# A change to a kernel

A Trainium2 kernel in raw Bass. Each change is traced through the code before it is run; then its result is given, and at the end why.

## The inputs

From the reference program:

~~~python
kernel_name = 'mk_gnn_resnorm_d4_gnn_r32_f0b73e'
~~~

The reference program's inputs, by name, type and shape:

~~~text
x: float32 [3125, 128]
src: int32 [100000]
dst: int32 [100000]
edge_attr_32: float32 [100000, 32]
edge_type_9: int32 [100000]
edge_weight: float32 [100000]
L0_gnn_W1: float32 [128, 128]
L0_gnn_b1: float32 [128]
L0_gnn_W2: float32 [128, 128]
L0_gnn_b2: float32 [128]
L1_gnn_Wq: float32 [128, 128]
L1_gnn_bq: float32 [128]
L1_gnn_Wk: float32 [128, 128]
L1_gnn_bk: float32 [128]
L1_gnn_Wv: float32 [128, 128]
L1_gnn_bv: float32 [128]
L1_gnn_We: float32 [32, 128]
L1_gnn_Wskip: float32 [128, 128]
L1_gnn_bskip: float32 [128]
L1_gnn_W1: float32 [128, 128]
L1_gnn_b1: float32 [128]
L1_gnn_W2: float32 [128, 128]
L1_gnn_b2: float32 [128]
L3_gnn_weights: float32 [3, 18, 128, 128]
L3_gnn_biases: float32 [3, 18, 128]
~~~

## The kernel

This version passes the check below. Parts that the changes do not touch are left out, as marked.

~~~python
from contextlib import ExitStack
import numpy as np
import concourse.bass as bass
from concourse import mybir
ALU = mybir.AluOpType
ACT = mybir.ActivationFunctionType
F32 = mybir.dt.float32
I32 = mybir.dt.int32
U16 = mybir.dt.uint16
BF16 = mybir.dt.bfloat16
AX = mybir.AxisListType
P = 128
D = 128
N = 3125
E = 100000
BLOCKS = -(-N // P)
ROWS = BLOCKS * P
TILES = -(-E // P)
EDGES = TILES * P
PAD_NODE = ROWS - 1
CHUNK = 5
# ... lines 22 to 24 left out
GROUP = 8
SLOTS = 64
RING = SLOTS // GROUP
ROUNDS = -(-PAIRS // (2 * GROUP))
PAIRS_PAD = ROUNDS * 2 * GROUP
PAIR_BLOCKS = -(-PAIRS_PAD // P)
PAIR_COLS = PAIR_BLOCKS * P
HEADS = 4
HEAD = D // HEADS
EDGE_DIM = 32
AW = D + HEADS
RELATIONS = 9
# ... lines 37 to 40 left out
REC = 4
# ... lines 42 to 44 left out
REGIONS = 4
# ... lines 46 to 48 left out
W_WAYS = 4
# ... lines 50 to 54 left out
SCAT = 17
# ... lines 56 to 59 left out
BANK = 512
# ... lines 61 to 71 left out
    def sb(self, name, shape, dt=F32):
        return self.stack.enter_context(self.nc.sbuf_tensor(name, shape, dt))
    def sem(self, name):
        s = self.nc.alloc_semaphore(name)
        Memory.spent.append(s)
        return s
class Chain:
    def __init__(self, eng, sem, start=0):
        self.eng, self.sem, self.start, self.n = eng, sem, start, 0
    def __call__(self, ins):
        self.n += 1
        ins.then_inc(self.sem, 1)
        self.eng.wait_ge(self.sem, self.start + self.n)
# ... lines 85 to 95 left out
        filled, loaded, placed = m.sem("filled"), m.sem("loaded"), m.sem("placed")
        consts, packed, counted, summed, flagged = (m.sem(n) for n in (
            "consts", "packed", "counted", "fall_sum", "flagged"))
        order, moved = m.sem("rec_order"), S["attr_moved"]
        blank, raw_in, in_place, turned, kept = m.sem("w_blank"), m.sem("raw_in"), S["w_in_place"], m.sem("w_turned"), m.sem("w_kept")
        listed, located = m.sem("listed"), m.sem("located")
        full = E // TILES
        rest = E - full * TILES
        even = full - full % 16
        nrest = N - (BLOCKS - 1) * P
        rec = S["rec"]
# ... lines 107 to 192 left out
            link(dve.tensor_copy(flag_f[:, :], S["ps"][0:1, 0:1]))
# ... lines 194 to 213 left out
        ones = m.sb(name + "_one", [P, TILES])
        rank = m.sb(name + "_rank", [P, TILES])
        at = m.sb(name + "_at", [P, TILES])
# ... lines 217 to 219 left out
        first = m.sb(name + "_first", [P, 1])
        ranked, prefixed, order, again = (m.sem(name + n) for n in ("_ranked", "_prefixed", "_order", "_again"))
# ... lines 222 to 241 left out
                step(dve.tensor_tensor(first[:, :], S["ps"][:, 0:1], total[:, :], ALU.add))
                step(dve.tensor_tensor(total[:, :], S["ps"][:, 1:2], total[:, :], ALU.add))
# ... lines 244 to 257 left out
def scatter_records(nc, S, name, target, attr_from=None, attr_to=None):
    with ExitStack() as stack:
        m = Memory(nc, stack)
        place = m.sb(name + "_place", [P, 2 * SCAT], I32)
# ... lines 262 to 265 left out
        fetched = [m.sem(f"{name}_fetched{h}") for h in range(2)]
# ... lines 267 to 270 left out
        def _(pool):
            def one_round(i, again):
                for h in range(2):
# ... lines 274 to 276 left out
                    pool.tensor_copy(place[:, h * SCAT:(h + 1) * SCAT],
                                     S["pos"][:, bass.ds(i * (2 * SCAT) + h * SCAT, SCAT)]).then_inc(copied[h], 1)
                    pool.tensor_copy(carry[:, h * SCAT * REC:(h + 1) * SCAT * REC],
                                     S["rec"][:, bass.ds(i * (2 * SCAT * REC) + h * SCAT * REC, SCAT * REC)]).then_inc(copied[h], 1)
                    pool.wait_ge(copied[h], i * 2 + 2)
                    pool.nop(nofuse=True)
                    if attr_from is not None:
                        pool.wait_ge(fetched[h], i * 16 + 16)
                        pool.nop(nofuse=True)
                    for j in range(h * SCAT, (h + 1) * SCAT):
                        pool.indirect_dma_start(
                            out=target, out_offset=bass.IndirectOffsetOnAxis(ap=place[:, j:j + 1], axis=0),
                            in_=carry[:, j * REC:(j + 1) * REC], in_offset=None).then_inc(sent[h], 16)
                        if attr_from is not None:
                            pool.indirect_dma_start(
                                out=attr_to, out_offset=bass.IndirectOffsetOnAxis(ap=place[:, j:j + 1], axis=0),
                                in_=feats[:, j * EDGE_DIM:(j + 1) * EDGE_DIM], in_offset=None).then_inc(sent[h], 16)
# ... lines 294 to 298 left out
        if attr_from is not None:
# ... lines 300 to 304 left out
            def _(sp):
                sp.wait_ge(aside, 16)
                whole = attr_from.rearrange("(p c) d -> p c d", p=P)
                def one_round(i, again):
                    for h in range(2):
                        if again:
                            sp.wait_ge(sent[h], i * per)
                        sp.dma_start(feats[:, h * SCAT * EDGE_DIM:(h + 1) * SCAT * EDGE_DIM].rearrange("p (c d) -> p c d", d=EDGE_DIM),
                                     whole[:, bass.ds(i * (2 * SCAT) + h * SCAT, SCAT), :]).then_inc(fetched[h], 16)
# ... lines 314 to 316 left out
def reload_records(nc, S, dram):
    with ExitStack() as stack:
        moved = Memory(nc, stack).sem("back_moved")
        block = stack.enter_context(nc.Block())
        @block.sync
# ... lines 322 to 329 stand in the diff
    return first, first + RECORD_PARTS[stage]
class Stair:
    def __init__(self, m, S, name, per, pair_blocks, outputs, stored=False):
        self.name, self.per, self.blocks, self.outputs, self.stored = name, per, pair_blocks, outputs, stored
        self.windows = per != P
        self.cols = pair_blocks * P
        self.steps_of = 2 * pair_blocks + SPLIT_BLOCKS if self.windows else 3 * pair_blocks
        self.rows = m.sb(name + "_rows", [P, pair_blocks, P * REC])
        self.fields = self.rows[:, :, :].rearrange("p b (e r) -> p b e r", r=REC)
        self.nodes = m.sb(name + "_nodes", [P, self.cols]) if stored else None
        self.high_i = m.sb(name + "_highi", [P, self.cols], I32) if self.windows else None
        self.high = m.sb(name + "_high", [P, self.cols]) if self.windows else None
        self.climb = m.sb(name + "_climb", [P, TILES])
        self.pair = m.sb(name + "_pair", [P, pair_blocks])
        self.limit = m.sb(name + "_limit", [P, pair_blocks])
        self.count = m.sb(name + "_count", [P, pair_blocks + SPLIT_BLOCKS])
        self.tile = m.sb(name + "_tile", [P, pair_blocks])
        self.tile_i = S["dst_tile"] if name == "dst" else m.sb(name + "_tilei", [P, pair_blocks], I32)
        self.blk = m.sb(name + "_blk", [P, pair_blocks])
        self.base = m.sb(name + "_base", [P, pair_blocks])
        self.held = m.sb(name + "_held", [P, pair_blocks])
        self.held_i = m.sb(name + "_heldi", [P, pair_blocks + SPLIT_BLOCKS], I32)
        self.part_i = m.sb(name + "_parti", [P, pair_blocks], I32)
        self.split = m.sb(name + "_split", [P, SPLIT_BLOCKS]) if self.windows else None
        self.columns = m.sb(name + "_columns", [P, self.steps_of])
        self.turned_columns = m.sb(name + "_rowsteps", [self.steps_of, P], I32)
def index_stage(nc, S, dram, tag, node_field, records, specs, send=None):
    with ExitStack() as stack:
# ... lines 358 to 360 left out
        wide = m.sb(tag + "_wide", [P, 2, widest])
        below = m.sb(tag + "_below", [P, TILES])
        ready, spread, tiled, stepped, flipped, listed = (m.sem(tag + n) for n in (
            "_iota", "_spread", "_tiled", "_stepped", "_flipped", "_listed"))
        got = [m.sem(f"{tag}_got{k}") for k in range(len(stairs))]
        order, built, turned, kept, filed, saved = (m.sem(tag + n) for n in (
            "_order", "_built", "_turned", "_kept", "_filed", "_saved"))
        outputs = [(s, array, what) for s in stairs for array, what in s.outputs]
# ... lines 369 to 373 left out
        def _(pool):
            for s in stairs:
                pool.iota(s.climb[:, :], pattern=[[s.per, TILES]], base=0, channel_multiplier=0,
                          allow_small_or_imprecise_dtypes=True).then_inc(ready, 1)
                pool.iota(s.limit[:, :], pattern=[[s.per * P, s.blocks]], base=s.per, channel_multiplier=s.per,
                          allow_small_or_imprecise_dtypes=True).then_inc(ready, 1)
                pool.iota(s.pair[:, :], pattern=[[P, s.blocks]], base=0, channel_multiplier=1,
                          allow_small_or_imprecise_dtypes=True).then_inc(ready, 1)
                if s.windows:
                    pool.iota(s.split[:, :], pattern=[[CHUNK_W * P, SPLIT_BLOCKS]], base=CHUNK_W, channel_multiplier=CHUNK_W,
                              allow_small_or_imprecise_dtypes=True).then_inc(ready, 1)
            whole = records.rearrange("(t e) r -> t (e r)", e=P)
            for k, s in enumerate(stairs):
                pool.wait_ge(tiled, k + 1)
                pool.nop(nofuse=True)
                for c in range(s.blocks):
                    pool.indirect_dma_start(out=s.rows[:, c, :], out_offset=None, in_=whole,
                                            in_offset=bass.IndirectOffsetOnAxis(ap=s.tile_i[:, c:c + 1], axis=0)).then_inc(got[k], 16)
# ... lines 392 to 418 left out
                        link(dve.tensor_scalar(below[:, :], S["ps"][:, 0:TILES], s.held[:, c:c + 1], 0.0, ALU.is_lt, ALU.add,
                                               accum_out=s.count[:, blocks + c:blocks + c + 1]))
                link(dve.tensor_tensor(s.climb[:, :], s.climb[:, :], S["ps"][:, 0:TILES], ALU.add))
# ... lines 422 to 457 left out
                dve.tensor_copy(s.turned_columns[:, :], S["ps"][0:s.steps_of, (3 + 4 * k) * BANK:(3 + 4 * k) * BANK + P]).then_inc(listed, 1)
# ... lines 459 to 526 left out
        ones = m.sb("sb_ones", [ROWS3, TILES])
        column = m.sb("sb_column", [ROWS3, TILES])
        through = m.sb("sb_through", [ROWS3, TILES])
        first = m.sb("sb_first", [ROWS3, 1])
        before = m.sb("sb_before", [ROWS3, 1])
        base_i = m.sb("sb_basei", [ROWS3, TILES], I32)
        digits = m.sb("sb_digits", [ROWS3, TILES], BF16)
        place = m.sb("sb_place", [P, TILES])
        order, ready, marked, added, asked, told, split, spread, ranked, chose = (m.sem("sb_" + n) for n in (
            "order", "ready", "marked", "added", "asked", "told", "split", "spread", "ranked", "chose"))
        moved, fetched = m.sem("sb_moved"), m.sem("sb_fetched")
        rv = S["rec"][:, :].rearrange("p (c r) -> p c r", r=REC)
        ps = S["ps"]
# ... lines 540 to 557 left out
                dve.tensor_scalar_mul(digit_of[lo:lo + 32, :], S["ident"][lo:lo + 32, lo:lo + BLOCKS], value).then_inc(ready, 1)
# ... lines 559 to 623 left out
        pool.indirect_dma_start(out=dram["rec_by_src"], out_offset=bass.IndirectOffsetOnAxis(ap=S["pos"][:, c:c + 1], axis=0),
                                in_=S["rec"][:, c * REC:(c + 1) * REC], in_offset=None).then_inc(S["sent"], 16)
def send_records(pool, S, dram, stage):
    first, last = part_of(stage)
    send_some(pool, S, dram, first, last)
    if last == TILES:
        pool.wait_ge(S["sent"], 16 * TILES)
# ... lines 631 to 643 left out
        evicted, saved = ([m.sem(f"ln_{n}{r}") for r in range(REGIONS)] for n in ("evicted", "saved"))
        ps, steps = S["ps"], S["win_steps"]
# ... lines 646 to 730 left out
def linked_sum(nc, S, dram, tag, which, weights=None, biases=None):
    WAYS = 4
# ... lines 733 to 738 left out
        ps, half = S["ps"], ROWS // 2
# ... lines 740 to 793 left out
def load_columns(nc, S, eng, name, table, start):
    base = table * PAIR_COLS
    limits = [(BLOCKS - 1) * AW, (BLOCKS - 1) * D, (SLOTS - 1) * D]
    _, values = nc.values_load_multi_w_load_instructions(
# ... lines 798 to 800 left out
def gather_sum(nc, S, dram, tag, name, table, index, fresh=True, back=False):
    width, WAYS = D, 4
# ... lines 803 to 805 left out
    with ExitStack() as stack:
        m = Memory(nc, stack)
        got = m.sb(tag + "_got", [P, SLOTS * D])
        hot = m.sb(tag + "_hot", [P, WAYS, GROUP, P])
        landed = [m.sem(f"{tag}_landed{q}") for q in range(RING)]
        summed, heated = ([m.sem(f"{tag}_{n}{q}") for q in range(WAYS)] for n in ("summed", "hot"))
        cleared, numbered = m.sem(tag + "_cleared"), m.sem(tag + "_numbered")
        loc, ps = S[name + "_loc"], S["ps"]
        iota = ps[:, 7 * BANK:7 * BANK + P]
        area = ps[:, 7 * BANK + P:7 * BANK + P + PIECE]
        if back:
# ... lines 817 to 844 stand in the diff
                    pool.nop(nofuse=True)
                for c in range(g * GROUP, min((g + 1) * GROUP, TILES)):
                    pool.indirect_dma_start(out=got[:, (c % SLOTS) * D:(c % SLOTS + 1) * D], out_offset=None, in_=table,
                                            in_offset=bass.IndirectOffsetOnAxis(ap=index[:, c:c + 1], axis=0)).then_inc(landed[g % RING], 16)
        @block.vector
        def _(dve):
            if fresh:
                dve.memset(ps[:, 0:BLOCKS * D], 0.0).then_inc(cleared, 1)
            dve.tensor_copy(iota[:, :], S["col"][:, :]).then_inc(numbered, 1)
            dve.wait_ge(numbered, 1)
            def compare(q, start):
                dve.tensor_tensor(hot[:, q], iota[:, :].unsqueeze(1).to_broadcast([P, GROUP, P]),
                                  loc[:, bass.ds(start, GROUP)].unsqueeze(2).to_broadcast([P, GROUP, P]), ALU.is_equal).then_inc(heated[q], 1)
            def bias(b):
                if b >= 2:
                    dve.wait_ge(saved[b % 2], 16 * (b // 2))
                for k in range(PIECES):
# ... lines 862 to 867 stand in the diff
                    dve.wait_ge(summed[q], i + 1)
# ... lines 869 to 874 stand in the diff
                        dve.wait_ge(summed[k % WAYS], i * (RING // WAYS) + (k // WAYS + 1))
                        compare(k % WAYS, start_of(i, k))
                for k in range(REST):
                    dve.wait_ge(summed[k % WAYS], (WHOLE * RING + k) // WAYS + 1)
                    compare(k % WAYS, start_of(WHOLE, k))
        @block.tensor
        def _(pe):
# ... lines 882 to 885 left out
            def landed_group(i, k, lands, pairs=GROUP):
                q = k % WAYS
                columns = load_columns(nc, S, mybir.EngineType.PE, name, 1, start_of(i, k))
                slots = load_columns(nc, S, mybir.EngineType.PE, name, 2, start_of(i, k))
                pe.wait_ge(heated[q], i * (RING // WAYS) + (k // WAYS + 1))
                if lands:
                    pe.wait_ge(landed[k], i * (16 * GROUP) + 16 * lands)
                for j in range(pairs):
                    last = pe.matmul(ps[:, bass.ds(columns[j], width)], hot[:, q, j, :], got[:, bass.ds(slots[j], width)],
# ... lines 895 to 897 left out
                return max(0, min(GROUP, TILES - n * GROUP))
            def rows_of(b, n):
                pe.wait_ge(heated[n % WAYS], n // WAYS + 1)
                for k in range(PIECES):
                    if b or k:
# ... lines 903 to 914 stand in the diff
                        landed_group(i, k, GROUP)
                for n in range(WHOLE * RING, GROUPS):
                    landed_group(WHOLE, n - WHOLE * RING, lands_in(n), size(n))
            for q in range(WAYS):
                pe.wait_ge(summed[q], GROUPS // WAYS + (q < GROUPS % WAYS) + 1)
def layer_norm(dve, link, S, rooted, root_of, t, out_of):
    for b in range(CHUNK):
        last = dve.bn_stats(S["stats"][:, b, :], t[:, b * D:(b + 1) * D])
    link(last)
    dve.nop(nofuse=True)
    for b in range(CHUNK):
        last = dve.bn_aggr(S["moments"][:, b, :], S["stats"][:, b, :])
# ... lines 927 to 931 left out
        last = dve.tensor_scalar(out_of(b), t[:, b * D:(b + 1) * D], S["moments"][:, b, 0:1],
                                 S["rstd"][:, b:b + 1], ALU.subtract, ALU.mult)
# ... lines 934 to 936 left out
def mlp_layer(nc, S, dram, tag, first):
    with ExitStack() as stack:
# ... lines 939 to 949 left out
        averaged, turned, kept, hidden, active, product, biased, gelued, rooted, order, normed = (
            m.sem(f"{tag}_{n}") for n in ("averaged", "turned", "kept", "hidden", "active", "product", "biased",
                                          "gelued", "rooted", "order", "normed"))
        ps, half = S["ps"], CW // 2
# ... lines 954 to 962 left out
        def _(dve):
            link = Chain(dve, order)
            def average(c):
# ... lines 966 to 972 left out
                dve.tensor_tensor(mixed(c).rearrange("p (b d) -> p b d", d=D), sums[:, :, 0:D],
                                  den[:, :, :].to_broadcast([P, CHUNK, D]), ALU.mult).then_inc(averaged, 1)
# ... lines 975 to 1037 left out
    WAYS, WIDE = 4, 4
# ... lines 1039 to 1048 left out
        cleared, summed, turned, kept, hidden, active, product, biased, gelued, varied, rooted, order, normed = (
            m.sem("f_" + n) for n in ("cleared", "summed", "turned", "kept", "hidden", "active", "product", "biased",
                                      "gelued", "varied", "rooted", "order", "normed"))
        ps, half = S["ps"], ROWS // 2
# ... lines 1053 to 1172 left out
        kv = m.sb("qkv_kv", [P, 2, CHUNK, 2 * D])
        turned, kept, product, split, drained = (m.sem("qkv_" + n) for n in ("turned", "kept", "product", "split", "drained"))
        saved = [m.sem(f"qkv_saved{k}") for k in range(2)]
        ps = S["ps"]
# ... lines 1177 to 1229 left out
def scores(nc, S, dram):
    STEP = P // EDGE_DIM
    WAYS = 6
# ... lines 1233 to 1236 left out
        kv = m.sb("sc_kv", [P, WAYS, STEP, 2 * D])
# ... lines 1238 to 1243 left out
        landed, featured, placed, turned, kept, heated, product, added, multiplied, scored, saved = (
            [m.sem(f"sc_{n}{h}") for h in range(WAYS)] for n in ("landed", "featured", "placed", "turned",
            "kept", "heated", "product", "added", "multiplied", "scored", "saved"))
        spread = [m.sem(f"sc_spread{h}") for h in range(WAYS)]
# ... lines 1248 to 1380 left out
def softmax_maxima(nc, S, dram):
    L = PAIRS_PAD
# ... lines 1383 to 1539 left out
def weigh_values(nc, S, dram):
# ... lines 1541 to 1544 left out
    with ExitStack() as stack:
# ... lines 1546 to 1605 left out
        def _(pe):
# ... lines 1607 to 1609 left out
            def group(i, q):
                columns = load_columns(nc, S, mybir.EngineType.PE, "dst", 1, start_of(i, q))
# ... lines 1612 to 1623 left out
def residual_norm(nc, S, dram, tag, light, out=None):
    with ExitStack() as stack:
# ... lines 1626 to 1630 left out
        varied, rooted, order, normed, saved = (m.sem(f"{tag}_{n}") for n in ("varied", "rooted", "order", "normed", "saved"))
        block = stack.enter_context(nc.Block())
        @block.vector
        def _(dve):
# ... lines 1635 to 1652 left out
            for b in range(BLOCKS):
                dve.tensor_scalar(x[:, b, :], tv[:, b, :], moments[:, b, 0:1], rstd[:, b:b + 1],
                                  ALU.subtract, ALU.mult).then_inc(normed, 1)
# ... lines 1656 to 1660 left out
        if out is not None:
            @block.sync
            def _(sp):
                whole, cut = (BLOCKS - 1) * P, BLOCKS // 2
                for lo, hi in ((0, cut), (cut, BLOCKS - 1)):
                    sp.wait_ge(normed, hi)
                    sp.dma_start(out[lo * P:hi * P, :].rearrange("(b p) d -> p b d", p=P),
                                 S["x"][:, lo * D:hi * D].rearrange("p (b d) -> p b d", d=D)).then_inc(saved, 16)
                sp.wait_ge(normed, BLOCKS)
                sp.dma_start(out[whole:N, :], S["x"][0:N - whole, (BLOCKS - 1) * D:]).then_inc(saved, 16)
# ... lines 1671 to 1702 stand in the diff
        def keep_rows(eng, b):
            eng.wait_ge(biased, (b + 1) * PIECES)
# ... lines 1705 to 1749 stand in the diff
            take_root(0)
            take_root(1)
            keep(0)
            for b in range(BLOCKS):
                if b % CHUNK == 0 and b // CHUNK + 2 < CHUNKS:
# ... lines 1755 to 1765 stand in the diff
                pe.wait_ge(normed, (c + 1) * CHUNK)
                if c:
                    pe.wait_ge(kept, c)
# ... lines 1769 to 1794 stand in the diff
                    n = b * PIECES + k
                    if n >= AREAS:
                        pe.wait_ge(biased, n - AREAS + 1)
                    pe.matmul(area(n), S["x_t"][:, b * D:(b + 1) * D], S["ms_w"][:, k * PIECE:(k + 1) * PIECE],
# ... lines 1799 to 1842 stand in the diff
            def front(c):
                part = slice(c * CHUNK, (c + 1) * CHUNK)
                step(dve.scalar_tensor_tensor(tv[:, part, :], tv[:, part, :], 0.25, x[:, part, :], ALU.mult, ALU.add))
                for b in range(c * CHUNK, (c + 1) * CHUNK):
                    last = dve.bn_stats(stats[:, b, :], tv[:, b, :])
# ... lines 1848 to 1852 left out
            def back(c):
# ... lines 1854 to 1856 left out
                for b in range(c * CHUNK, (c + 1) * CHUNK):
                    dve.tensor_scalar(x[:, b, :], tv[:, b, :], moments[:, b, 0:1], rstd[:, b:b + 1],
                                      ALU.subtract, ALU.mult).then_inc(normed, 1)
# ... lines 1860 to 1864 left out
            for b in range(BLOCKS):
                if b % CHUNK == 0 and b // CHUNK + 2 < CHUNKS:
                    front(b // CHUNK + 2)
                if b % CHUNK == 0 and b // CHUNK + 1 < CHUNKS:
                    back(b // CHUNK + 1)
                if b >= 3:
                    dve.wait_ge(saved[b % 3], 16 * (b // 3))
                for k in range(PIECES):
                    n = b * PIECES + k
# ... lines 1874 to 1889 stand in the diff
    dram = {
        "rec_by_dst": scratch("rec_by_dst", [EDGES, REC]), "rec_by_src": scratch("rec_by_src", [EDGES, REC]),
# ... lines 1892 to 1898 stand in the diff
    Memory.spent = []
    with ExitStack() as stack:
        m = Memory(nc, stack)
        S = {
            "ident": m.sb("ident", [P, P]), "strict": m.sb("strict", [P, P]), "ones": m.sb("ones", [P, P]),
            "col": m.sb("col", [P, P]), "part": m.sb("part", [P, 1]), "flag": m.sb("flag_i", [1, 1], I32),
            "x": m.sb("x_rows", [P, BLOCKS * D]),
            "dst_loc": m.sb("dst_loc", [P, PAIR_COLS]), "d_src": m.sb("d_src", [P, PAIR_COLS], I32),
            "dst_steps": m.sb("dst_steps", [1, 3 * PAIR_COLS], I32),
# ... lines 1908 to 1985 left out
~~~

## The check

Each version is built for the chip and then run in the instruction-level simulator with its race detector on. The run must end, and the outputs must be finite and agree with the reference within bounds. A version can fail by a data race, a semaphore race, a deadlock, NaN or inf, wrong values, a read of memory that it has not written, or a refusal by the build. The simulator fills memory that was never written with NaN and refuses most reads of bytes that still belong to an earlier tile. The race detector takes semaphore waits and drains, with what follows from them, as order. Queue order serves between TensorE's matmuls and transposes, except in the row-tile case below; on another engine it does not order a compute instruction's write after an earlier compute instruction's read, whatever the distance. It also counts as data races, when nothing orders them, two engines on one PSUM bank and 32-partition quadrant, reads included; two matmuls from different row tiles of one tiling mode into one bank and quadrant; and two Pool instructions in which different Q7 cores both read or both write the same 16 partitions, the cores being counted from each operand's start partition. A wait on an engine's compute instruction covers its earlier compute instructions. Most reads of SBUF or PSUM bytes last written under another tensor's name are refused, padding included.

## Change 1, to the kernel above

~~~diff
--- before.py
+++ after.py
@@ -322,8 +322,8 @@
         def _(sp):
             sp.dma_start(S["rec"][:, :], dram["rec_by_dst"].rearrange("(p c) r -> p (c r)", p=P)).then_inc(moved, 16)
             sp.wait_ge(moved, 16)
-RECORD_PARTS = {"index": 6, "link": 302, "l0": 76, "m0": 36, "project": 23, "maxima": 104, "weigh": 112, "m1": 42, "l2": 0}
-RECORD_PARTS["l2"] = TILES - sum(RECORD_PARTS.values())
+RECORD_PARTS = {"index": 6, "link": 302, "l0": 70, "m0": 30, "project": 22, "maxima": 82, "weigh": 100, "m1": 42, "l2": 76, "norm": 0}
+RECORD_PARTS["norm"] = TILES - sum(RECORD_PARTS.values())
 def part_of(stage):
     names = list(RECORD_PARTS)
     first = sum(RECORD_PARTS[n] for n in names[:names.index(stage)])
@@ -817,28 +817,77 @@
             y = m.sb(tag + "_y", [P, 2, HW])
             product, biased = m.sem(tag + "_product"), m.sem(tag + "_biased")
             saved = [m.sem(f"{tag}_saved{k}") for k in range(2)]
+            s = Stair(m, S, "src", P, PAIR_BLOCKS, None)
+            firsts = m.sb("si_firsts", [1, TILES])
+            wide = S["rec"][:, 0:2 * PAIR_COLS].rearrange("p (n c) -> p n c", n=2)
+            below = S["rec"][:, 2 * PAIR_COLS:2 * PAIR_COLS + TILES]
+            tile_rows = s.rows
+            full, rest = divmod(TILES, P)
+            fetched, stored, carried, ready, climbing, tiled, got_rows, stepped, flipped, listed, order, packed, built, flat, placed, filed = (
+                m.sem("si_" + k) for k in ("fetched", "stored", "carried", "ready", "climbing", "tiled", "gotrows", "stepped", "flipped",
+                                           "listed", "order", "packed", "built", "flat", "placed", "filed"))
+            by_src = dram["rec_by_src"].rearrange("(t e) r -> t (e r)", e=P)
+            free = ps[:, 6 * BANK + P:7 * BANK]
+            flats = [(array, k, lo, min(lo + 3 * P, cols)) for k, (array, cols) in enumerate(((S["src_loc"], PAIR_COLS), (S["s_msg"], TILES)))
+                     for lo in range(0, cols, 3 * P)]
+            CLIMB_AT, ROWS_AT, FLIP_AT, STEPS_AT, LOCAL_AT, NAMED_AT, ROWS_BEFORE = 3, 8, 6, 7, 24, 30, 8
+            flat_at = {(LOCAL_AT, NAMED_AT)[f[1]] + 2 + f[2] // (3 * P): k for k, f in enumerate(flats)}
         block = stack.enter_context(nc.Block())
         def start_of(i, q):
             return i * (RING * GROUP) + q * GROUP
         beside = {(15 * b) // 4: b for b in range(BLOCKS)} if back else {}
         def size(n):
             return min(GROUP, PAIRS - n * GROUP)
-        def keep_rows(eng, k):
-            for b in range(k, BLOCKS, 2):
+        def keep_rows(eng, k, first, last):
+            for b in range(first + k, last, 2):
                 eng.wait_ge(biased, (b + 1) * PIECES)
                 eng.dma_start(dram["y_back"][b * P:(b + 1) * P, :], y[:, k, :]).then_inc(saved[k], 16)
-            eng.wait_ge(saved[k], 16 * ((BLOCKS + 1 - k) // 2))
+            if last == BLOCKS:
+                eng.wait_ge(saved[k], 16 * ((BLOCKS + 1 - k) // 2))
         @block.sync
         def _(sp):
             if back:
-                keep_rows(sp, 0)
+                even = TILES // 16 * 16
+                sp.dma_start(firsts[0:1, 0:even].rearrange("o (a b) -> o a b", a=16),
+                             by_src[0:even, 0:1].rearrange("(a b) o -> o a b", a=16), allow_slow_non_contiguous=True).then_inc(fetched, 16)
+                sp.dma_start(firsts[0:1, even:TILES], by_src[even:TILES, 0:1].rearrange("a o -> o a"),
+                             allow_slow_non_contiguous=True).then_inc(fetched, 16)
+                sp.wait_ge(fetched, 32)
+                sp.dma_start(dram["src_firsts"].rearrange("(a n) -> a n", a=1), firsts[:, :]).then_inc(stored, 16)
+                sp.wait_ge(stored, 16)
+                sp.dma_start(s.climb[:, :], dram["src_firsts"].rearrange("(a n) -> a n", a=1).to_broadcast([P, TILES])).then_inc(climbing, 16)
+                keep_rows(sp, 0, 0, ROWS_BEFORE)
+                sp.wait_ge(listed, 1)
+                sp.dma_start(S["src_steps"][0:1, :].rearrange("o (c p) -> o c p", p=P), s.turned_columns[:, :]).then_inc(filed, 16)
+                sp.wait_ge(built, 1)
+                sp.dma_start(tile_rows[:, 0:full, :], by_src[0:full * P, :].rearrange("(c p) r -> p c r", p=P)).then_inc(carried, 16)
+                sp.dma_start(tile_rows[0:rest, full, :], by_src[full * P:TILES, :]).then_inc(carried, 16)
+                keep_rows(sp, 0, ROWS_BEFORE, BLOCKS)
+                sp.wait_ge(filed, 16)
         @block.scalar
         def _(act):
             if back:
-                keep_rows(act, 1)
+                keep_rows(act, 1, 0, ROWS_BEFORE)
+                for n, (array, k, lo, hi) in enumerate(flats):
+                    act.wait_ge(flat, n + 1)
+                    act.activation(array[:, lo:hi], free[:, 0:hi - lo], ACT.Copy).then_inc(placed, 1)
+                keep_rows(act, 1, ROWS_BEFORE, BLOCKS)
+                act.wait_ge(placed, len(flats))
         @block.gpsimd
         def _(pool):
+            if back:
+                pool.iota(below, pattern=[[P, TILES]], base=0, channel_multiplier=0, allow_small_or_imprecise_dtypes=True).then_inc(ready, 1)
+                pool.iota(s.limit[:, :], pattern=[[P * P, s.blocks]], base=P, channel_multiplier=P,
+                          allow_small_or_imprecise_dtypes=True).then_inc(ready, 1)
+                pool.iota(s.pair[:, :], pattern=[[P, s.blocks]], base=0, channel_multiplier=1,
+                          allow_small_or_imprecise_dtypes=True).then_inc(ready, 1)
             for g in range(TILE_GROUPS):
+                if back and g == ROWS_AT + RING:
+                    pool.wait_ge(tiled, 1)
+                    pool.nop(nofuse=True)
+                    for c in range(s.blocks):
+                        pool.indirect_dma_start(out=s.rows[:, c, :], out_offset=None, in_=by_src,
+                                                in_offset=bass.IndirectOffsetOnAxis(ap=s.tile_i[:, c:c + 1], axis=0)).then_inc(got_rows, 16)
                 freed = g - RING + 3
                 if g >= RING:
                     pool.wait_ge(summed[freed % WAYS], freed // WAYS + 2)
@@ -862,6 +911,38 @@
                     dve.wait_ge(product, b * PIECES + k + 1)
                     dve.tensor_tensor(y[:, b % 2, k * PIECE:(k + 1) * PIECE], area,
                                       S["ms_b"][:, HW + k * PIECE:HW + (k + 1) * PIECE], ALU.add).then_inc(biased, 1)
+            def climb():
+                link = Chain(dve, order)
+                dve.wait_ge(ready, 3)
+                dve.wait_ge(climbing, 16)
+                link(dve.tensor_tensor(s.climb[:, :], s.climb[:, :], below, ALU.add))
+                for c in range(s.blocks):
+                    link(dve.tensor_scalar(below, s.climb[:, :], s.limit[:, c:c + 1], 0.0, ALU.is_lt, ALU.add,
+                                           accum_out=s.count[:, c:c + 1]))
+                link(dve.tensor_scalar(s.tile[:, :], s.count[:, 0:s.blocks], 1.0, 1.0, ALU.max, ALU.subtract))
+                dve.tensor_copy(s.tile_i[:, :], s.tile[:, :]).then_inc(tiled, 1)
+                link(dve.tensor_tensor(s.blk[:, :], s.pair[:, :], s.tile[:, :], ALU.subtract))
+                link(dve.tensor_scalar_mul(s.base[:, :], s.blk[:, :], float(P)))
+                link(dve.tensor_scalar_min(s.held[:, :], s.blk[:, :], float(BLOCKS - 1)))
+                dve.wait_ge(tiled, 1)
+                link(dve.tensor_scalar(s.part_i[:, :], s.tile_i[:, :], SLOTS - 1, None, ALU.bitwise_and))
+                link(dve.tensor_copy(s.blk[:, :], s.part_i[:, :]))
+                for n, (source, factor) in enumerate(((s.held, AW), (s.held, D), (s.blk, D))):
+                    link(dve.tensor_scalar_mul(s.columns[:, n * s.blocks:(n + 1) * s.blocks], source[:, :], float(factor)))
+                dve.engine_nop().then_inc(stepped, 1)
+            w = [wide[:, k, :].rearrange("p (b e) -> p b e", e=P) for k in range(2)] if back else None
+            def locals_of():
+                dve.wait_ge(got_rows, 16 * s.blocks)
+                dve.tensor_tensor(w[0], s.fields[:, :, :, 0], s.base[:, :].unsqueeze(2).to_broadcast([P, s.blocks, P]),
+                                  ALU.subtract).then_inc(built, 1)
+            def rows_named():
+                t = tile_rows[:, :, :].rearrange("p b (e r) -> p b e r", r=REC)
+                dve.wait_ge(carried, 32)
+                dve.scalar_tensor_tensor(w[1][0:rest, full, :], t[0:rest, full, :, 1], float(RELATIONS),
+                                         t[0:rest, full, :, 2], ALU.mult, ALU.add).then_inc(packed, 1)
+                dve.wait_ge(packed, 1)
+                dve.scalar_tensor_tensor(w[1][:, 0:full, :], t[:, 0:full, :, 1], float(RELATIONS),
+                                         t[:, 0:full, :, 2], ALU.mult, ALU.add).then_inc(built, 1)
             if back:
                 for n in range(GROUPS):
                     i, q = divmod(n, WAYS)
@@ -869,6 +950,17 @@
                     compare(q, n * GROUP)
                     if n - 1 in beside:
                         bias(beside[n - 1])
+                    if n == CLIMB_AT:
+                        climb()
+                    if n == STEPS_AT + WAYS:
+                        dve.wait_ge(flipped, 1)
+                        dve.tensor_copy(s.turned_columns[:, :], free[0:s.steps_of, 0:P]).then_inc(listed, 1)
+                    if n == LOCAL_AT:
+                        locals_of()
+                    if n == NAMED_AT:
+                        rows_named()
+                dve.wait_ge(built, 2)
+                dve.wait_ge(listed, 1)
             else:
                 with dve.Fori(0, WHOLE) as i:
                     for k in range(RING):
@@ -903,12 +995,27 @@
                         pe.wait_ge(biased, b * PIECES + k)
                     pe.matmul(area, S["x_t"][:, b * D:(b + 1) * D], S["ms_w"][:, HW + k * PIECE:HW + (k + 1) * PIECE],
                               start=True, stop=True).then_inc(product, 1)
+            def flatten(n):
+                array, k, lo, hi = flats[n]
+                pe.wait_ge(listed, 1)
+                pe.wait_ge(built, k + 1)
+                if n:
+                    pe.wait_ge(placed, n)
+                for at in range(lo, hi, P):
+                    tall = min(P, hi - at)
+                    last = pe.transpose(free[:, at - lo:at - lo + tall], wide[0:tall, k, at:at + P], S["ident"][0:tall, 0:tall])
+                last.then_inc(flat, 1)
             if back:
                 for n in range(GROUPS):
                     i, k = divmod(n, RING)
                     landed_group(i, k, lands_in(n), size(n))
                     if n in beside:
                         rows_of(beside[n], n + 1)
+                    if n == FLIP_AT:
+                        pe.wait_ge(stepped, 1)
+                        pe.transpose(free[0:s.steps_of, 0:P], s.columns[:, :], S["ident"][:, :]).then_inc(flipped, 1)
+                    if n in flat_at:
+                        flatten(flat_at[n])
             else:
                 with pe.Fori(0, WHOLE) as i:
                     for k in range(RING):
@@ -1671,32 +1778,23 @@
                 sp.wait_ge(saved, 48)
 def norm_and_messages(nc, S, dram):
     AREAS = 4
-    CLIMB_AT, STEPS_AT, OUTPUTS_AT, FLAT_AT = 3, 10, 16, 19
+    LISTED_AT, FLAT_AT = 3, 5
     with ExitStack() as stack:
         m = Memory(nc, stack)
         y = m.sb("ms_y", [P, 3, HW])
-        s = Stair(m, S, "src", P, PAIR_BLOCKS, None)
-        wide = m.sb("ms_wide", [P, 3, s.cols])
-        tile_rows = m.sb("ms_tiles", [P, 2, PAIR_BLOCKS, P * REC])
+        wide = m.sb("ms_wide", [P, PAIR_COLS])
+        tile_rows = m.sb("ms_tiles", [P, PAIR_BLOCKS, P * REC])
         full, rest = divmod(TILES, P)
-        carried = [m.sem(f"ms_carried{k}") for k in range(2)]
-        firsts = m.sb("ms_firsts", [1, TILES])
-        below = m.sb("ms_below", [P, TILES])
         turned, kept, product, biased = (m.sem("ms_" + n) for n in ("turned", "kept", "product", "biased"))
         saved = [m.sem(f"ms_saved{k}") for k in range(3)]
-        ready, fetched, spread, tiled, got, stepped, flipped, listed, order, built, flat, placed, filed = (m.sem("ms_" + n) for n in (
-            "ready", "fetched", "spread", "tiled", "got", "stepped", "flipped", "listed", "order", "built", "flat", "placed", "filed"))
-        packed = m.sem("ms_packed")
+        carried, packed, built, flat, placed = (m.sem("ms_" + k) for k in ("carried", "packed", "built", "flat", "placed"))
         stats = m.sb("n2_stats", [P, BLOCKS, 6])
         moments = m.sb("n2_moments", [P, BLOCKS, 2])
         var, root, rstd = (m.sb("n2_" + n, [P, BLOCKS]) for n in ("var", "root", "rstd"))
         varied, rooted, n_order, normed = (m.sem("n2_" + n) for n in ("varied", "rooted", "order", "normed"))
         ps = S["ps"]
-        climbing = ps[:, 6 * BANK:6 * BANK + TILES]
-        flipping = ps[0:s.steps_of, 6 * BANK:6 * BANK + P]
-        flattening = ps[:, 6 * BANK:6 * BANK + s.cols]
-        outputs = ((S["src_loc"], s.cols), (S["s_msg"], TILES), (S["d_msg"], TILES))
-        whole, by_dst = (dram[k].rearrange("(t e) r -> t (e r)", e=P) for k in ("rec_by_src", "rec_by_dst"))
+        flattening = ps[:, 6 * BANK:6 * BANK + TILES]
+        by_dst = dram["rec_by_dst"].rearrange("(t e) r -> t (e r)", e=P)
         block = stack.enter_context(nc.Block())
         def area(n):
             return ps[:, (2 + n % AREAS) * BANK:(2 + n % AREAS) * BANK + PIECE]
@@ -1705,45 +1803,20 @@
             eng.dma_start(dram["y_forward"][b * P:(b + 1) * P, :], y[:, b % 3, :]).then_inc(saved[b % 3], 16)
         @block.sync
         def _(sp):
-            even = TILES // 16 * 16
-            starts = whole[:, 0:1]
-            sp.dma_start(firsts[0:1, 0:even].rearrange("o (a b) -> o a b", a=16),
-                         starts[0:even, :].rearrange("(a b) o -> o a b", a=16), allow_slow_non_contiguous=True).then_inc(fetched, 16)
-            sp.dma_start(firsts[0:1, even:TILES], starts[even:TILES, :].rearrange("a o -> o a"),
-                         allow_slow_non_contiguous=True).then_inc(fetched, 16)
-            for k, rows in enumerate((whole, by_dst)):
-                sp.dma_start(tile_rows[:, k, 0:full, :], rows[0:full * P, :].rearrange("(c p) r -> p c r", p=P)).then_inc(carried[k], 16)
-                sp.dma_start(tile_rows[0:rest, k, full, :], rows[full * P:TILES, :]).then_inc(carried[k], 16)
+            sp.dma_start(tile_rows[:, 0:full, :], by_dst[0:full * P, :].rearrange("(c p) r -> p c r", p=P)).then_inc(carried, 16)
+            sp.dma_start(tile_rows[0:rest, full, :], by_dst[full * P:TILES, :]).then_inc(carried, 16)
             for b in range(0, BLOCKS, 2):
                 keep_rows(sp, b)
-                if b == FLAT_AT - 1:
-                    sp.wait_ge(listed, 1)
-                    sp.dma_start(S["src_steps"][0:1, :].rearrange("o (c p) -> o c p", p=P), s.turned_columns[:, :]).then_inc(filed, 16)
-            sp.wait_ge(filed, 16)
             for k in range(3):
                 sp.wait_ge(saved[k], 16 * ((BLOCKS + 2 - k) // 3))
         @block.gpsimd
         def _(pool):
-            pool.iota(s.climb[:, :], pattern=[[P, TILES]], base=0, channel_multiplier=0,
-                      allow_small_or_imprecise_dtypes=True).then_inc(ready, 1)
-            pool.iota(s.limit[:, :], pattern=[[P * P, s.blocks]], base=P, channel_multiplier=P,
-                      allow_small_or_imprecise_dtypes=True).then_inc(ready, 1)
-            pool.iota(s.pair[:, :], pattern=[[P, s.blocks]], base=0, channel_multiplier=1,
-                      allow_small_or_imprecise_dtypes=True).then_inc(ready, 1)
-            pool.wait_ge(tiled, 1)
-            pool.nop(nofuse=True)
-            for c in range(s.blocks):
-                pool.indirect_dma_start(out=s.rows[:, c, :], out_offset=None, in_=whole,
-                                        in_offset=bass.IndirectOffsetOnAxis(ap=s.tile_i[:, c:c + 1], axis=0)).then_inc(got, 16)
+            send_records(pool, S, dram, "norm")
         @block.scalar
         def _(act):
             def keep(c):
                 act.wait_ge(turned, c + 1)
                 act.activation(S["x_t"][:, c * CW:(c + 1) * CW], ps[:, 0:CW], ACT.Copy).then_inc(kept, 1)
-            def place(n):
-                array, cols = outputs[n]
-                act.wait_ge(flat, n + 1)
-                act.activation(array[:, :], flattening[:, 0:cols], ACT.Copy).then_inc(placed, 1)
             def take_root(c):
                 act.wait_ge(varied, c + 1)
                 act.activation(root[:, c * CHUNK:(c + 1) * CHUNK], var[:, c * CHUNK:(c + 1) * CHUNK], ACT.Sqrt).then_inc(rooted, 1)
@@ -1755,11 +1828,12 @@
                     take_root(b // CHUNK + 2)
                 if b % CHUNK == 1 and b + CHUNK < BLOCKS:
                     keep(b // CHUNK + 1)
-                if 0 <= b - FLAT_AT < len(outputs):
-                    place(b - FLAT_AT)
+                if b == FLAT_AT:
+                    act.wait_ge(flat, 1)
+                    act.activation(S["d_msg"][:, :], flattening, ACT.Copy).then_inc(placed, 1)
                 if b % 2:
                     keep_rows(act, b)
-            act.wait_ge(placed, len(outputs))
+            act.wait_ge(placed, 1)
         @block.tensor
         def _(pe):
             def turn(c):
@@ -1769,26 +1843,15 @@
                 for b in range(CHUNK):
                     last = pe.transpose(ps[:, b * D:(b + 1) * D], S["x"][:, c * CW + b * D:c * CW + (b + 1) * D], S["ident"][:, :])
                 last.then_inc(turned, 1)
-            def flatten(n):
-                pe.wait_ge(built, n + 1)
-                if n:
-                    pe.wait_ge(placed, n)
-                for lo in range(0, outputs[n][1], P):
-                    tall = min(P, outputs[n][1] - lo)
-                    last = pe.transpose(flattening[:, lo:lo + tall], wide[0:tall, n, lo:lo + P], S["ident"][0:tall, 0:tall])
+            def flatten():
+                pe.wait_ge(built, 1)
+                for lo in range(0, TILES, P):
+                    tall = min(P, TILES - lo)
+                    last = pe.transpose(flattening[:, lo:lo + tall], wide[0:tall, lo:lo + P], S["ident"][0:tall, 0:tall])
                 last.then_inc(flat, 1)
             turn(0)
             pe.wait_ge(S["ms_loaded"], 32)
             for b in range(BLOCKS):
-                if b == CLIMB_AT:
-                    pe.wait_ge(fetched, 32)
-                    for lo in range(0, TILES, BANK):
-                        last = pe.matmul(climbing[:, lo:min(lo + BANK, TILES)], S["ones"][0:1, :], firsts[0:1, lo:min(lo + BANK, TILES)],
-                                         start=True, stop=True)
-                    last.then_inc(spread, 1)
-                if b == STEPS_AT:
-                    pe.wait_ge(stepped, 1)
-                    pe.transpose(flipping, s.columns[:, :], S["ident"][:, :]).then_inc(flipped, 1)
                 if b % CHUNK == 0:
                     pe.wait_ge(kept, b // CHUNK + 1)
                 for k in range(PIECES):
@@ -1799,44 +1862,19 @@
                               start=True, stop=True).then_inc(product, 1)
                 if b % CHUNK == 1 and b + CHUNK < BLOCKS:
                     turn(b // CHUNK + 1)
-                if 0 <= b - FLAT_AT < len(outputs):
-                    if b == FLAT_AT:
-                        pe.wait_ge(listed, 1)
-                    flatten(b - FLAT_AT)
+                if b == FLAT_AT:
+                    flatten()
         @block.vector
         def _(dve):
-            link = Chain(dve, order)
-            def climb():
-                dve.wait_ge(spread, 1)
-                dve.wait_ge(ready, 3)
-                link(dve.tensor_tensor(s.climb[:, :], s.climb[:, :], climbing, ALU.add))
-                for c in range(s.blocks):
-                    link(dve.tensor_scalar(below[:, :], s.climb[:, :], s.limit[:, c:c + 1], 0.0, ALU.is_lt, ALU.add,
-                                           accum_out=s.count[:, c:c + 1]))
-                link(dve.tensor_scalar(s.tile[:, :], s.count[:, 0:s.blocks], 1.0, 1.0, ALU.max, ALU.subtract))
-                dve.tensor_copy(s.tile_i[:, :], s.tile[:, :]).then_inc(tiled, 1)
-                link(dve.tensor_tensor(s.blk[:, :], s.pair[:, :], s.tile[:, :], ALU.subtract))
-                link(dve.tensor_scalar_mul(s.base[:, :], s.blk[:, :], float(P)))
-                link(dve.tensor_scalar_min(s.held[:, :], s.blk[:, :], float(BLOCKS - 1)))
-                dve.wait_ge(tiled, 1)
-                link(dve.tensor_scalar(s.part_i[:, :], s.tile_i[:, :], SLOTS - 1, None, ALU.bitwise_and))
-                link(dve.tensor_copy(s.blk[:, :], s.part_i[:, :]))
-                for n, (source, factor) in enumerate(((s.held, AW), (s.held, D), (s.blk, D))):
-                    link(dve.tensor_scalar_mul(s.columns[:, n * s.blocks:(n + 1) * s.blocks], source[:, :], float(factor)))
-                dve.engine_nop().then_inc(stepped, 1)
-            def outputs_of():
-                dve.wait_ge(got, 16 * s.blocks)
-                f = s.fields
-                w = [wide[:, n, :].rearrange("p (b e) -> p b e", e=P) for n in range(3)]
-                dve.tensor_tensor(w[0], f[:, :, :, 0], s.base[:, :].unsqueeze(2).to_broadcast([P, s.blocks, P]), ALU.subtract).then_inc(built, 1)
-                for k in range(2):
-                    t = tile_rows[:, k, :, :].rearrange("p b (e r) -> p b e r", r=REC)
-                    dve.wait_ge(carried[k], 32)
-                    dve.scalar_tensor_tensor(w[1 + k][0:rest, full, :], t[0:rest, full, :, 1 - k], float(RELATIONS),
-                                             t[0:rest, full, :, 2], ALU.mult, ALU.add).then_inc(packed, 1)
-                    dve.wait_ge(packed, k + 1)
-                    dve.scalar_tensor_tensor(w[1 + k][:, 0:full, :], t[:, 0:full, :, 1 - k], float(RELATIONS),
-                                             t[:, 0:full, :, 2], ALU.mult, ALU.add).then_inc(built, 1)
+            def list_rows():
+                t = tile_rows[:, :, :].rearrange("p b (e r) -> p b e r", r=REC)
+                w = wide[:, :].rearrange("p (b e) -> p b e", e=P)
+                dve.wait_ge(carried, 32)
+                dve.scalar_tensor_tensor(w[0:rest, full, :], t[0:rest, full, :, 0], float(RELATIONS),
+                                         t[0:rest, full, :, 2], ALU.mult, ALU.add).then_inc(packed, 1)
+                dve.wait_ge(packed, 1)
+                dve.scalar_tensor_tensor(w[:, 0:full, :], t[:, 0:full, :, 0], float(RELATIONS),
+                                         t[:, 0:full, :, 2], ALU.mult, ALU.add).then_inc(built, 1)
             step = Chain(dve, n_order)
             tv = S["x_t"][:, :].rearrange("p (b d) -> p b d", d=D)
             x = S["x"][:, :].rearrange("p (b d) -> p b d", d=D)
@@ -1874,16 +1912,11 @@
                     dve.wait_ge(product, n + 1)
                     dve.tensor_tensor(y[:, b % 3, k * PIECE:(k + 1) * PIECE], area(n),
                                       S["ms_b"][:, k * PIECE:(k + 1) * PIECE], ALU.add).then_inc(biased, 1)
-                if b == CLIMB_AT:
-                    climb()
-                if b == STEPS_AT:
-                    dve.wait_ge(flipped, 1)
-                    dve.tensor_copy(s.turned_columns[:, :], flipping).then_inc(listed, 1)
-                if b == OUTPUTS_AT:
-                    outputs_of()
+                if b == LISTED_AT:
+                    list_rows()
             dve.wait_ge(biased, BLOCKS * PIECES)
             dve.wait_ge(normed, BLOCKS)
-            dve.wait_ge(built, 3)
+            dve.wait_ge(built, 1)
 def gnn_kernel(nc, ins, out):
     def scratch(name, shape, dt=F32):
         return nc.dram_tensor(name, shape, dt, kind="Internal").ap()
@@ -1892,7 +1925,7 @@
         "attr": scratch("attr", [EDGES, EDGE_DIM]), "attr_given": scratch("attr_given", [EDGES, EDGE_DIM]),
         "attr_pairs": scratch("attr_pairs", [PAIR_COLS, P, EDGE_DIM]),
         "linked": scratch("linked", [2, WINDOWS, KEYS, P]), "loc": scratch("loc", [PAIR_COLS, P]),
-        "node": scratch("node", [PAIR_COLS * P + P]), "kv": scratch("kv", [ROWS, 2 * D]),
+        "node": scratch("node", [PAIR_COLS * P + P]), "src_firsts": scratch("src_firsts", [TILES]), "kv": scratch("kv", [ROWS, 2 * D]),
         "ve": scratch("ve", [PAIRS_PAD // 4, P, 4 * D]), "alpha": scratch("alpha", [HEADS, PAIR_COLS, P]),
         "y_forward": scratch("y_forward", [ROWS, HW]), "y_back": scratch("y_back", [ROWS, HW]),
     }
~~~

### Trace

1. Hunks in order.
 - RECORD_PARTS: smaller parts and a new last key "norm".
 - gather_sum, back setup: a "src" Stair, `firsts`, views `wide` and `below` on S["rec"], sixteen "si_" semaphores, `free` in PSUM bank 6.
 - SP, ACT and Pool bodies: first-node fetch, broadcast, step store, tile rows; six copies from `free`; three iotas and seven row gathers.
 - DVE: `climb`, `locals_of`, `rows_named` at n=3, 24, 30; step copy at 11. PE: flip at 6, `flatten` at 26–28 and 32–34.
 - norm_and_messages: src work removed, d_msg kept, `send_records(..., "norm")` on Pool.
 - DRAM: `src_firsts` of TILES.

2. Numbers. BLOCKS=25, TILES=782. PAIRS is left out; one pair per tile plus one per block boundary gives 806, so PAIR_BLOCKS=7, PAIR_COLS=896, GROUPS=101. The new parts sum to 6+302+70+30+22+82+100+42+76=730, so norm sends 52. `last == TILES` now holds in norm, where Pool waits `16 * TILES`. Does anything read rec_by_src earlier? norm no longer does; the printed readers sit in the back gather, a later block. The call order is left out, but d_msg is made in norm and consumed by that gather, which fixes it.

3. S["rec"] reuse. It is [P, 782*4=3128] F32. `wide` takes 0..1792 and `below` 1792..2574. The scatter DMAs that read it were waited for in norm. Pool writes `below` by iota; DVE waits `ready` 3. `wide[0]` is written whole by locals_of. `wide[1]` is written for blocks 0–5 on all partitions and for block 6 on partitions 0–13; flatten of s_msg at 768 reads `wide[0:14, ...]`. No unwritten byte is read.

4. First-node chain. even=768. Two fetches, wait 32, store to src_firsts, wait 16, broadcast into `s.climb`, and DVE waits `climbing` 16. Every DRAM or SBUF dependency here has a full-count wait. The removed PE broadcast through `spread` is replaced by `climbing`, and the removed PSUM operand by `below`. In `climb()` each dependent step goes through `link`, and tile_i is read after `wait_ge(tiled, 1)`. Sound.

5. `s.rows` is used twice. Pool gathers into it at g=16 after `tiled`; DVE waits got_rows 112; the subtraction increments `built`. SP waits `built` 1 before overwriting the same tensor with tile rows, so the read is finished. rows_named waits `carried` 32. Both uses carry one name. Closed by `sp.wait_ge(built, 1)`.

6. PSUM width. The accumulators are 25*128=3200 columns: six banks plus columns 0–127 of bank 6, block 24. `free` is columns 128–511 of bank 6. Flats are 0–384, 384–768, 768–896 and 0–384, 384–768, 768–782: six entries, each within 384 columns.

7. Do the transposes spoil block 24? A `first_mm` write clears the bits of the whole bank on its quadrants, not the data, as the Trainium skill's PSUM page states. The last flat is at group 34. Destination-sorted pairs reach block 24 in the last groups, about 98 onward. Its columns still hold the memset zero then; the first product overwrites, later ones add. No partial sum exists to be lost. The flags of the accumulating matmul (lines 895–897) are left out; the memset scheme implies no start flag.

8. Deadlock.
 - n=3: DVE climb needs Pool's iotas (issued first) and SP's broadcast (before any biased wait). PE at n=3 needs heated 4, which follows.
 - n=6: PE waits `stepped`, given at DVE n=3. DVE n=11 needs group 7, past the flip.
 - Pool at g=16 waits `tiled`, long given; DVE n=24 needs those gathers.
 - PE 26: rows_of(7) needs biased from DVE n=27, which needs group 23. flatten(0) then has listed and built 1. PE 27 waits `placed` 1; ACT must first pass b=7, biased 24, given at DVE n=27 without PE's help beyond its rows_of(7) at 26.
 - PE 30 needs heated 31, after rows_named; SP reached the tile rows after b=6 (biased 21, DVE n=23).
 - bias(10) at n=38 needs saved[0] 80, the b=8 store after the tile rows. bias(11) at n=42 needs saved[1] 80, the b=9 store after the six copies; flat 6 comes at PE 34. All progress.

9. Bank 6 between engines. The flip follows the memset through `stepped`. DVE reads the flip before `listed`, for which flatten waits. Flat n+1 waits `placed` n+1 copies. Is the sixth copy ordered before PE's block 24 writes at about group 98? PE waits only `placed` 5. The remaining path is ACT's b=9 store, issued behind the copy, then saved[1] 80, DVE bias(11), heated, PE. The path rests on an ACT-issued DMA's completion covering the earlier ACT instruction. The check says a wait on an engine's compute instruction covers its earlier compute instructions; the Trainium skill does not say that this holds for a DMA issued from that engine. In time the gap is about 60 groups. This is the open risk.

10. norm. `flattening` is 782 columns over banks 6 and 7, in 128-wide pieces that never cross a bank; products use banks 2–5 and turns 0–1. tile_rows is loaded first by SP, list_rows waits `carried` 32, PE at b=5 waits `built`, ACT at b=5 waits `flat`. DVE reaches b=3 without needing either, and ACT's `varied` wait at b=5 is met from DVE b=5. No cycle.

11. Space. The back gather holds got 32768, hot 16384, y 9216, rows 14336, climb 3128, firsts 3128 and about 1 KB of small arrays, near 80 KB. The old norm stage held about 79 KB beside the same permanent tensors, so growth is small. The semaphore total cannot be formed.

12. Operands. Pool touches only SBUF; the DVE scalar_tensor_tensor inputs start at partition 0; ACT writes I32 s_msg from PSUM just as `place` wrote its arrays. Semaphores with several DMAs (fetched, carried, got_rows) are waited at full count.

13. Weighing. Values, order of stages and waits trace through. The riskiest access is PE's late write into bank 6 against ACT's sixth read of `free`; it closes through `dve.wait_ge(saved[b % 2], 16 * (b // 2))` if the DMA carries ACT's order. A pass is the likelier forecast, with a data race as the alternative.

Verdict before the run: it passes the check (chance of passing: 60 in 100).

### Result

The version failed with a data race.

~~~text
PsumBankConflict: PSUM bank conflict (core 0): PE WRITE(ps) and the earlier Activation READ(ps) both use PSUM bank 6, partitions 0-31, and nothing orders them: the earlier instruction is Activation instruction #1353 and engine PE is only synchronized with Activation instructions through #1352.
Prior Instruction I-15657 : ACT Activation wait:S[si_flat]>=6 out=[dt.int32@s_msg_set+768:[[782, 128], [1, 14]]] in=[dt.float32@ps_set+3200:[[4096, 128], [1, 14]], 0, 1, 0] func=ActivationFunctionType.Copy  update:S[si_placed]++1
Current Instruction I-29607 :  PE Matmult out=[dt.float32@ps_set:R[PE_tmp_29605][[4096, 128], [1, 128]]] in=[dt.float32@g3_got_set:R[PE_tmp_29601][[8192, 128], [1, 128]], dt.float32@g3_hot_set+3072:[[4096, 128], [1, 128]]] start_tensor_calc=False stop_tensor_calc=True tile_size=(128, 128) tile_position=(0, 0) 
~~~

## Trying a fix

Step 9 found this fault. ACT #1353, waiting si_flat>=6, is the sixth copy, into s_msg columns 768–781; PE's matmul into bank 6 is ordered only through #1352, the fifth. PE lacks a direct wait for `placed` to reach `len(flats)` after its last flatten.

~~~diff
--- before.py
+++ after.py
@@ -1017,4 +1017,6 @@
                     if n in flat_at:
                         flatten(flat_at[n])
+                        if n == max(flat_at):
+                            pe.wait_ge(placed, len(flats))
             else:
                 with pe.Fori(0, WHOLE) as i:
~~~

After group 34, PE waits for `placed` 6, so every later matmul follows all six ACT reads of `free`. The sixth copy needs only flat 6, which PE has already issued, and earlier copies need nothing from PE after group 34, so no cycle arises. No memory or semaphore is added. A pass is likely; the remaining risk is a later fault that the conflict hid, such as reuse of S["rec"] in left-out lines. Chance of passing: 84 in 100.

The patched version passed the check.

The pass confirms that one direct PE wait for the sixth copy removes the conflict, with no second fault behind it in this check; the patched version was not run on a chip. The patch cures the fault. It gives up the overlap of that copy with PE's work after group 34. The forecast's worry about `S["rec"]` guessed at left-out lines, and the run bore out no such fault.

## Why change 1 failed

PE's wait for `placed` 5 orders the fifth copy and the ACT compute instructions before it, but not the sixth. A DMA's completion speaks for its data, not for an earlier compute instruction of the issuing engine that its issue did not wait for. The Trainium skill's PSUM page asks for the increment on the producing instruction and for guards by bank and quadrant. Before the change, PE's later printed writes in `norm_and_messages` used banks 2–5.

A chip supplies no such order either, though about 60 groups make an overlap unlikely.

The trace in hindsight. Step 9 counted the waits correctly and called the path through `saved[1]` the open risk. The run shows that this path does not count as order: the b=9 store's increment comes from the DMA, and its issue did not wait for the sixth copy.

The false step is step 13. It wrote that the waits trace through, closed the pair on an "if" and forecast a pass, although no wait of PE named the last copy.

The old `norm_and_messages` had the same `if n: pe.wait_ge(placed, n)`, which was enough there. Step 7 described the late writes of block 24 and step 9 set them against the missing wait; the weighing went wrong.

To carry over. When a transpose-and-evict loop over a PSUM scratch moves beside accumulation in the same bank, check that the later writes to that bank and quadrant are ordered after the last eviction too. A wait that covers the evicting instruction, or a later compute instruction of its engine, gives that order; a later DMA from that engine does not, unless its issue waited for the eviction.
